# A change to a kernel

A Trainium2 kernel in raw Bass. Each change is traced through the code before it is run; then its result is given, and at the end why.

## The inputs

The reference program's inputs, by name, type and shape:

~~~text
L0_attn_x: float32 [4, 1024, 128]
L0_attn_Wqkv_w: float32 [384, 128]
L0_attn_Wqkv_b: float32 [384]
L0_attn_gn_w: float32 [128]
L0_attn_gn_b: float32 [128]
L0_attn_out_w: float32 [128, 128]
L0_attn_out_b: float32 [128]
L0_ffn_router_w: float32 [16, 128]
L0_ffn_bias: float32 [16]
L0_ffn_gate_w: float32 [16, 128, 128]
L0_ffn_up_w: float32 [16, 128, 128]
L0_ffn_down_w: float32 [16, 128, 128]
L0_ffn_sh_gate_w: float32 [128, 256]
L0_ffn_sh_up_w: float32 [128, 256]
L0_ffn_sh_down_w: float32 [256, 128]
~~~

## The kernel

This version passes the check below. Parts that the changes do not touch are left out, as marked.

~~~python
from contextlib import ExitStack
import concourse.bass as bass
from concourse import mybir
F32 = mybir.dt.float32
F32R = mybir.dt.float32r
ALU = mybir.AluOpType
ACT = mybir.ActivationFunctionType
AX = mybir.AxisListType
P = 128
HEAD = 4
EPS = 1e-5
GROUPS, PER_GROUP = 4, 4
TOP_GROUPS, TOP_K = 2, 4
ROUTED_SCALE = 2.5
SHARED = 2
BLOCK = 512
TILES = BLOCK // P
NEAR_ZERO = 2.0 ** -24
TAKEN = -2.0 ** 126
FIRSTS = (3.0e38, 2.5e38, 2.0e38, 1.5e38)
def macaron_kernel(nc, x, Wqkv_w, Wqkv_b, gn_w, gn_b, out_w, out_b, router_w, bias,
                   gate_w, up_w, down_w, sh_gate_w, sh_up_w, sh_down_w, out):
    BATCH, SEQ, D = x.shape
    E = router_w.shape[0]
    UNITS = SHARED + E
    PAIR = 2 * UNITS
    BT = SEQ // P
    NBLK = BATCH * SEQ // BLOCK
    STEPS = 2 * NBLK
    PAIRS = STEPS // 2
    LAST = PAIRS - 1
    ATT0, ATT1 = 2, BATCH + 2
    LAG = 4
    TS = 2
    SLOTS = 4
    ESEM = 4
    CSEM = 2
    AHEAD = 10
    ROUTE_OPS = 20
    CONSTS = 11
    IDENT_AT = 4
    ATT_OPS = 20
    assert D == P and BT * P == SEQ and NBLK == 2 * BATCH and E == GROUPS * PER_GROUP
    x_v = x.rearrange("b (p j) d -> b p j d", j=BT)
    out_v = out.rearrange("b (p h j) d -> b h p j d", h=2, j=TILES)
    ctx = ExitStack()
    with ctx:
        def sb(name, shape, dt=F32):
            return ctx.enter_context(nc.sbuf_tensor(name, shape, dt))
        def pb(name):
            return ctx.enter_context(nc.psum_tensor(name, [P, 512], F32))
        def sem(name):
            return ctx.enter_context(nc.semaphore(name))
        X = sb("X", [P, BATCH * BT, P])
        W_in = sb("W_in", [P, UNITS, 3, P])
        W_hi = sb("W_hi", [P, UNITS, 3, P], F32R)
        W_lo = sb("W_lo", [P, UNITS, 3, P], F32R)
        XT = sb("XT", [P, BLOCK])
        XT_hi = sb("XT_hi", [P, 2, BLOCK], F32R)
        XT_lo = sb("XT_lo", [P, 2, BLOCK], F32R)
        S = sb("S", [P, 2, BLOCK])
        T = sb("T", [P, TS, BLOCK])
        A = sb("A", [P, SLOTS, BLOCK])
        A_hi = sb("A_hi", [P, SLOTS, BLOCK], F32R)
        A_lo = sb("A_lo", [P, SLOTS, BLOCK], F32R)
        CB = sb("CB", [P, E, BLOCK])
        YT = sb("YT", [P, BLOCK])
# ... lines 68 to 73 left out
        XN = sb("XN", [P, TILES, P])
# ... lines 75 to 94 left out
        comb = sb("comb", [P, P])
        CT = sb("CT", [E * TILES, P])
        ones = sb("ones", [P, P])
        ident = sb("ident", [P, P])
        warm = sb("warm", [P, 1])
        half = sb("half", [P, BT])
        before = sb("before", [P, TILES, GROUPS, GROUPS])
# ... lines 102 to 104 left out
        RT = sb("RT", [P, E])
        ebias = sb("ebias", [P, E])
        Wq = sb("Wq", [P, P + 1])
        Wk_in = sb("Wk_in", [P, P])
        Wv_in = sb("Wv_in", [P, P])
        Wo_in = sb("Wo_in", [P, P])
# ... lines 111 to 113 left out
        bk = sb("bk", [P, 1])
        bvb = sb("bvb", [P, P])
        bob = sb("bob", [P, P])
        gw = sb("gw", [P, 1])
        gb = sb("gb", [P, 1])
# ... lines 119 to 124 left out
        XA = sb("XA", [P, BT, P + 1])
        XAT = sb("XAT", [P, BT, P])
        GS = sb("GS", [P, P + 1])
# ... lines 128 to 135 left out
        AT = sb("AT", [P, P + 1])
# ... lines 137 to 153 left out
        gateP = [pb("gateP0"), pb("gateP1")]
        upP = [pb("upP0"), pb("upP1")]
        yP = pb("yP")
        prepP = pb("prepP")
        backP = pb("backP")
        attP = pb("attP")
        combT = nc.dram_tensor("combT", [STEPS, E, BLOCK], F32, kind="Internal").ap()
        x_first, x_rest = sem("x_first"), sem("x_rest")
        w_in = [sem(f"w_in{i}") for i in range(1 + E // ESEM)]
        router_in, small_in = sem("router_in"), sem("small_in")
        ebias_in, x_second = sem("ebias_in"), sem("x_second")
        const_seq = sem("const_seq")
        w_hi_done, w_lo_done, w_lo_late = sem("w_hi_done"), sem("w_lo_done"), sem("w_lo_late")
        setup_psum, setup_sb = sem("setup_psum"), sem("setup_sb")
        gate_done, up_done, down_done = sem("gate_done"), sem("up_done"), sem("down_done")
        silu_done, mul_done = sem("silu_done"), sem("mul_done")
        gate_weighted = sem("gate_weighted")
        high_done, low_done = sem("high_done"), sem("low_done")
        y_copied, y_back, x_updated = sem("y_copied"), sem("y_back"), sem("x_updated")
        stats_seq, rstd_ready, xn_ready = sem("stats_seq"), sem("rstd_ready"), sem("xn_ready")
        xt_done, xt_hi_ready, xt_lo_ready = sem("xt_done"), sem("xt_hi_ready"), sem("xt_lo_ready")
        xt_ready = sem("xt_ready")
        logits_done, silu_route, route_seq = sem("logits_done"), sem("silu_route"), sem("route_seq")
        norm_seq = sem("norm_seq")
        z_ready, row_added = sem("z_ready"), sem("row_added")
        ct_done, ct_ready, ct_stored = sem("ct_done"), sem("ct_ready"), sem("ct_stored")
        cb_in = [sem(f"cb_in{i}") for i in range(E // CSEM)]
        stored = sem("stored")
        att_seq = sem("att_seq")
        att_pow = sem("att_pow")
# ... lines 184 to 186 left out
        attended = sem("attended")
        block = ctx.enter_context(nc.Block())
        def gate_left(step, w):
            if w < SHARED:
                return silu_done, UNITS * step + w + 1
            return gate_weighted, E * step + w - SHARED + 1
        @block.sync
        def _(sp):
            sp.dma_start(X[:, 0:TILES, :], x_v[0][:, 0:TILES, :]).then_inc(x_first, 16)
            sp.dma_start(R_in[:, :], router_w).then_inc(router_in, 16)
            sp.dma_start(ebias[:, :], bias.unsqueeze(0).broadcast_to([P, E])).then_inc(ebias_in, 16)
            for i, w in enumerate((sh_gate_w, sh_up_w)):
                sp.dma_start(W_in[:, 0:SHARED, i, :],
                             w.rearrange("d (s f) -> d s f", s=SHARED)).then_inc(w_in[0], 16)
            sp.dma_start(W_in[:, 0:SHARED, 2, :],
                         sh_down_w.rearrange("(s f) d -> f s d", s=SHARED)).then_inc(w_in[0], 16)
            for g in range(E // ESEM):
                for i, w in enumerate((gate_w, up_w, down_w)):
                    sp.dma_start(W_in[:, SHARED + g * ESEM:SHARED + (g + 1) * ESEM, i, :],
                                 w[g * ESEM:(g + 1) * ESEM].rearrange("e k m -> k e m")
                                 ).then_inc(w_in[1 + g], 16)
                if g == 0:
                    sp.dma_start(X[:, TILES:BT, :], x_v[0][:, TILES:BT, :]).then_inc(x_second, 16)
            for b in range(1, BATCH):
                sp.dma_start(X[:, b * BT:(b + 1) * BT, :], x_v[b]).then_inc(x_rest, 16)
            for dst, src in ((Wq[:, 0:P], Wqkv_w[0:P]),
                             (Wq[:, P:P + 1], Wqkv_b[0:P].unsqueeze(1)),
                             (Wk_in[:, :], Wqkv_w[P:2 * P]),
                             (Wv_in[:, :], Wqkv_w[2 * P:3 * P]),
                             (Wo_in[:, :], out_w),
                             (bk[:, :], Wqkv_b[P:2 * P].unsqueeze(1)),
                             (gw[:, :], gn_w.unsqueeze(1)),
                             (gb[:, :], gn_b.unsqueeze(1)),
                             (bvb[:, :], Wqkv_b[2 * P:3 * P].unsqueeze(0).broadcast_to([P, P])),
                             (bob[:, :], out_b.unsqueeze(0).broadcast_to([P, P]))):
                sp.dma_start(dst, src).then_inc(small_in, 16)
            def spread_weights(t, first):
                sp.wait_ge(ct_ready, t + 1)
                sp.dma_start(combT[bass.ds(t, 1)].rearrange("o e (j p) -> (o e j) p", p=P),
                             CT[:, :]).then_inc(ct_stored, 16)
                sp.wait_ge(ct_stored, 16 * (t + 1))
                for g in range(E // CSEM):
                    if not first:
                        sp.wait_ge(gate_weighted, E * (t - 1) + (g + 1) * CSEM)
                    src = combT[bass.ds(t, 1), g * CSEM:(g + 1) * CSEM, :]
                    sp.dma_start(CB[:, g * CSEM:(g + 1) * CSEM, :],
                                 src.broadcast_to([P, CSEM, BLOCK])).then_inc(cb_in[g], 16)
            def store(t):
                sp.wait_ge(x_updated, t + 1)
                blk = t - NBLK
                dst = out_v[bass.ds(blk // 2, 1), bass.ds(blk % 2, 1)]
                sp.dma_start(dst.rearrange("b h p j d -> (b h p) j d"),
                             X[:, bass.ds(blk * TILES, TILES), :]).then_inc(stored, 16)
            spread_weights(0, True)
            with sp.Fori(1, NBLK + 1) as t:
                spread_weights(t, False)
            with sp.Fori(NBLK + 1, STEPS) as t:
                spread_weights(t, False)
                store(t - 1)
            store(STEPS - 1)
            sp.wait_ge(stored, 16 * NBLK)
        @block.gpsimd
        def _(pool):
            def split_low(unit):
                pool.wait_ge(w_hi_done, unit + 1)
                pool.tensor_tensor(W_lo[:, unit, :, :], W_in[:, unit, :, :],
                                   W_hi[:, unit, :, :].bitcast(F32),
                                   ALU.subtract).then_inc(w_lo_done, 1)
            def split_activations(n, slot):
                pool.wait_ge(high_done, n + 1)
                pool.tensor_tensor(A_lo[:, slot, :], A[:, slot, :], A_hi[:, slot, :].bitcast(F32),
                                   ALU.subtract).then_inc(low_done, 1)
            def step_rstd(t):
                pool.wait_ge(stats_seq, 4 * (t + 1))
                pool.tensor_tensor(rstd[:, :], vareps[:, :], half[:, 0:TILES],
                                   ALU.pow).then_inc(rstd_ready, 1)
                pool.wait_ge(rstd_ready, 2 * t + 1)
                pool.tensor_tensor(shift[:, :], nmean[:, :], rstd[:, :], ALU.mult).then_inc(rstd_ready, 1)
            def next_low(t, q):
                pool.wait_ge(xt_hi_ready, t + 1)
                pool.tensor_tensor(XT_lo[:, q, :], XT[:, :], XT_hi[:, q, :].bitcast(F32),
                                   ALU.subtract).then_inc(xt_lo_ready, 1)
            pool.memset(ident[:, :], 0.0).then_inc(const_seq, 1)
            pool.memset(half[:, :], -0.5).then_inc(const_seq, 1)
            pool.memset(ones[:, :], 1.0).then_inc(const_seq, 1)
            pool.wait_ge(const_seq, 3)
            pool.affine_select(out=ident[:, :], in_=ident[:, :], compare_op=ALU.not_equal, fill=1.0,
                               base=0, pattern=[[-1, P]], channel_multiplier=1).then_inc(const_seq, 1)
            step_rstd(0)
            pool.memset(before[:, :, :, :], 1.0).then_inc(const_seq, 1)
            pool.memset(XA[:, :, :], 1.0).then_inc(const_seq, 1)
            pool.memset(blk1[:, :], 1.0).then_inc(const_seq, 1)
            pool.memset(Gc[:, :], 0.0).then_inc(const_seq, 1)
            pool.wait_ge(const_seq, 8)
            pool.affine_select(out=before[:, :, :, :], in_=before[:, :, :, :], compare_op=ALU.is_ge,
                               fill=0.0, base=-1, pattern=[[0, TILES], [1, GROUPS], [-1, GROUPS]],
                               channel_multiplier=0).then_inc(const_seq, 1)
            heads = blk1[:, :].rearrange("p (h c) -> p h c", c=HEAD)
            pool.affine_select(out=heads, in_=heads, compare_op=ALU.is_ge, fill=0.0, base=0,
                               pattern=[[-HEAD, P // HEAD], [0, HEAD]],
                               channel_multiplier=1).then_inc(const_seq, 1)
            pool.wait_ge(const_seq, 10)
            pool.affine_select(out=heads, in_=heads, compare_op=ALU.is_ge, fill=0.0, base=HEAD - 1,
                               pattern=[[HEAD, P // HEAD], [0, HEAD]],
                               channel_multiplier=-1).then_inc(const_seq, 1)
            def pair(p, first, attention, last):
                n = PAIR * p
                for u in range(PAIR):
                    w, s = u % UNITS, u // UNITS
                    early = first and s == 0
                    if early and u < 3:
                        split_low(2 * SHARED + 2 * u)
                        split_low(2 * SHARED + 2 * u + 1)
                    if early and w == 1:
                        step_rstd(1)
                    if w == 13 and not last:
                        step_rstd(2 * p + s + 2)
                    if w == (7 if early else 1) and not (last and s == 1):
                        next_low(2 * p + s + 1, (s + 1) % 2)
                    if attention and u == 3:
                        pool.wait_ge(att_seq, ATT_OPS * (p - ATT0) + 4)
                        pool.tensor_tensor(arstd[:, :], avar[:, :], half[:, :],
                                           ALU.pow).then_inc(att_pow, 1)
                        pool.wait_ge(att_pow, 3 * (p - ATT0) + 1)
                        pool.tensor_tensor(ashift[:, :], anmean[:, :], arstd[:, :],
                                           ALU.mult).then_inc(att_pow, 1)
                    if attention and u == 27:
                        pool.wait_ge(att_seq, ATT_OPS * (p - ATT0) + 15)
                        pool.tensor_tensor(grstd[:, :], gvar[:, :], half[:, 0:1],
                                           ALU.pow).then_inc(att_pow, 1)
                    if not (first and u == 0):
                        split_activations(n + u - 1, (u - 1) % SLOTS)
# ... lines 319 to 331 left out
        def _(pe):
            def product(dst, hi_w, lo_w, hi_x, lo_x, start, stop):
                pe.matmul(dst, hi_w, hi_x, start=start, stop=False)
                pe.matmul(dst, lo_w, hi_x, start=False, stop=False)
                return pe.matmul(dst, hi_w, lo_x, start=False, stop=stop)
            def down(n, u, t):
                w = u % UNITS
                if w == 0 and not (isinstance(t, int) and t == 0):
                    pe.wait_ge(y_copied, t)
                pe.wait_ge(low_done, n + u + 1)
                product(yP[:, :], W_hi[:, w, 2, :], W_lo[:, w, 2, :], A_hi[:, u % SLOTS, :],
                        A_lo[:, u % SLOTS, :], w == 0, w == UNITS - 1).then_inc(down_done, 1)
            def transpose_back(t):
                pe.wait_ge(y_copied, t + 1)
                for j in range(TILES):
                    mm = pe.transpose(backP[:, j * P:(j + 1) * P], YT[:, j * P:(j + 1) * P], ident[:, :])
                mm.then_inc(y_back, 1)
            def transpose_next(t):
                pe.wait_ge(xn_ready, 2 * (t + 1))
                if not (isinstance(t, int) and t == 0):
                    pe.wait_ge(ct_ready, t)
                for j in range(TILES):
                    mm = pe.transpose(prepP[:, j * P:(j + 1) * P], XN[:, j, :], ident[:, :])
                mm.then_inc(xt_done, 1)
            def logits(t):
                pe.wait_ge(xt_ready, t + 1)
                for j in range(TILES):
                    mm = pe.matmul(prepP[:, j * E:(j + 1) * E], XT[:, j * P:(j + 1) * P], RT[:, :],
                                   start=True, stop=True)
                mm.then_inc(logits_done, 1)
            def transpose_weights(t):
                pe.wait_ge(route_seq, ROUTE_OPS * (t + 1))
                pe.transpose(prepP[:, 0:P], comb[:, :], ident[:, :]).then_inc(ct_done, 1)
            def attention_stage(u, b):
                v = ATT_OPS * b
                if u == 9:
                    pe.wait_ge(xa_ready, b + 1)
                    for j in range(BT):
                        mm = pe.matmul(attP[:, 0:P + 1], XA[:, j, 0:P], XA[:, j, :],
                                       start=(j == 0), stop=(j == BT - 1))
                    mm.then_inc(att_pe, 1)
                if u in (9, 12):
                    g = (u - 9) // 3
                    if g == 0:
                        pe.wait_ge(x_updated, 2 * (b + ATT0))
                    else:
                        pe.wait_ge(att_act, 6 * b + 2)
                    for j in range(TILES):
                        mm = pe.transpose(backP[:, j * P:(j + 1) * P], XA[:, g * TILES + j, 0:P], ident[:, :])
                    mm.then_inc(att_pe, 1)
                if u == 13:
                    pe.wait_ge(att_act, 6 * b + 1)
                    pe.wait_ge(att_seq, v + 5)
                    pe.matmul(attP[:, 0:P], GS[:, 0:P], WvT[:, :], start=True, stop=True)
                    pe.matmul(attP[:, P:2 * P], s_row[:, :], WvT[:, :], start=True, stop=True)
                    pe.matmul(attP[:, 2 * P:3 * P], s_row[:, :], ident[:, :],
                              start=True, stop=True).then_inc(att_pe, 1)
                if u == 16:
                    pe.wait_ge(att_seq, v + 8)
                    pe.matmul(attP[:, 0:P], WkT[:, :], P1[:, :], start=True, stop=True).then_inc(att_pe, 1)
                if u == 18:
                    pe.wait_ge(att_seq, v + 10)
                    pe.matmul(attP[:, 0:P + 1], Mm[:, :], Wq[:, :], start=True, stop=True)
                    pe.matmul(attP[:, 2 * P:3 * P], Wq[:, 0:P], Mm[:, :],
                              start=True, stop=True).then_inc(att_pe, 1)
                if u == 20:
                    pe.wait_ge(att_act, 6 * b + 5)
                    pe.matmul(attP[:, 0:P + 1], Am[:, :], Gc[:, :], start=True, stop=True).then_inc(att_pe, 1)
                if u == 23:
                    pe.wait_ge(att_seq, v + 12)
                    pe.matmul(attP[:, 2 * P:2 * P + 1], blkm[:, :], chmean[:, :],
                              start=True, stop=True).then_inc(att_pe, 1)
                if u == 26:
                    pe.wait_ge(att_seq, v + 14)
                    pe.matmul(attP[:, 3 * P:3 * P + 1], blkm[:, :], dev2[:, :],
                              start=True, stop=True).then_inc(att_pe, 1)
                if u == 31:
                    pe.wait_ge(att_seq, v + 19)
                    pe.matmul(attP[:, 0:P], ATs[:, :], WoT[:, :], start=True, stop=True)
                    pe.matmul(attP[:, P:2 * P], zb[:, :], WoT[:, :], start=True, stop=True).then_inc(att_pe, 1)
                if u == 34:
                    pe.wait_ge(att_act, 6 * b + 6)
                    pe.wait_ge(att_seq, v + 20)
                    pe.wait_ge(x_updated, 2 * (b + ATT0) + 1)
                    for g, bank in enumerate((attP, backP)):
                        for j in range(TILES):
                            mm = pe.matmul(bank[:, j * P:(j + 1) * P], XAT[:, g * TILES + j, :], Bm[:, :],
                                           start=True, stop=True)
                        mm.then_inc(att_pe, 1)
            def pair(p, first, attention, last, after=False):
                n, t0 = PAIR * p, 2 * p
                for u in range(PAIR + (LAG if last else 0)):
                    w, s = u % UNITS, u // UNITS
                    if u < PAIR:
                        if first and u < UNITS:
                            if u < AHEAD:
                                pe.wait_ge(w_lo_done, u + 1)
                            else:
                                pe.wait_ge(w_lo_late, u + 1 - AHEAD)
                        if w == 0:
                            pe.wait_ge(xt_lo_ready, t0 + s + 1)
                        left = gate_left(t0 + (u - 2) // UNITS, (u - 2) % UNITS)
                        for i, (dst, done, left) in enumerate(((gateP[u % 2], gate_done, left),
                                                               (upP[u % 2], up_done, (mul_done, n + u - 1)))):
                            if not (first and u < 2):
                                pe.wait_ge(*left)
                            product(dst[:, :], W_hi[:, w, i, :], W_lo[:, w, i, :], XT_hi[:, s, :],
                                    XT_lo[:, s, :], True, True).then_inc(done, 1)
                    if not (first and u < LAG):
                        down(n, u - LAG, t0 + (u - LAG) // UNITS)
                    if w == 6 and not (first and s == 0):
                        if attention and s == 1:
                            pe.wait_ge(att_act, 6 * (p - ATT0) + 3)
                        if s == 0 and after:
                            pe.wait_ge(attended, 2 * (p - ATT0 + 1))
                        transpose_back(t0 + s - 1)
                    if first and u == 1:
                        transpose_weights(0)
                    if first and u == 6:
                        pe.wait_ge(small_in, 16 * 10)
                        for i, matrix in enumerate((Wk_in, Wv_in, Wo_in)):
                            mm = pe.transpose(attP[:, i * P:(i + 1) * P], matrix[:, :], ident[:, :])
                        mm.then_inc(setup_psum, 1)
                    early = first and s == 0
                    if early and w == 5:
                        transpose_next(1)
                    if not (last and s >= 1):
                        if w == (7 if early else 1):
                            logits(t0 + s + 1)
                        if w == (16 if early else 11):
                            transpose_weights(t0 + s + 1)
                    if w == 17 and not last:
                        transpose_next(t0 + s + 2)
                    if attention:
                        attention_stage(u, p - ATT0)
            pe.wait_ge(const_seq, IDENT_AT)
            pe.wait_ge(router_in, 16)
            pe.transpose(attP[:, 3 * P:3 * P + E], R_in[:, :], ident[0:E, 0:E]).then_inc(setup_psum, 1)
            transpose_next(0)
            pe.wait_ge(setup_sb, 1)
# ... lines 472 to 482 left out
        def _(act):
            def split_high(unit):
                if unit == 0:
                    act.wait_ge(w_in[0], 48)
                if unit >= SHARED and (unit - SHARED) % ESEM == 0:
                    act.wait_ge(w_in[1 + (unit - SHARED) // ESEM], 48)
                act.copy(W_hi[:, unit, :, :], W_in[:, unit, :, :]).then_inc(w_hi_done, 1)
            def copy_y(t):
                act.wait_ge(down_done, UNITS * (t + 1))
                act.copy(YT[:, :], yP[:, :]).then_inc(y_copied, 1)
            def normalise(t, blk, part):
                act.wait_ge(rstd_ready, 2 * (t + 1))
                for j in range(part * TILES // 2, (part + 1) * TILES // 2):
                    ins = act.activation(XN[:, j, :], X[:, bass.ds(blk * TILES + j, 1), :]
                                         .rearrange("p o d -> p (o d)"), ACT.Identity,
                                         scale=rstd[:, j:j + 1], bias=shift[:, j:j + 1])
                ins.then_inc(xn_ready, 1)
            def next_high(t, q):
                act.wait_ge(xt_ready, t + 1)
                act.copy(XT_hi[:, q, :], XT[:, :]).then_inc(xt_hi_ready, 1)
            def route_silu(t):
                act.wait_ge(route_seq, ROUTE_OPS * t + 2)
                act.activation(sil[:, :, :], lg[:, :, :], ACT.Silu).then_inc(silu_route, 1)
            def copy_weights(t):
                act.wait_ge(ct_done, t + 1)
                if not (isinstance(t, int) and t == 0):
                    act.wait_ge(ct_stored, 16 * t)
                act.copy(CT[:, :], prepP[0:E * TILES, 0:P]).then_inc(ct_ready, 1)
            def attention_stage(u, b):
                if 4 <= u < 8:
                    if u == 4:
                        act.wait_ge(att_pow, 3 * b + 2)
                    for j in range(2 * (u - 4), 2 * (u - 3)):
                        ins = act.activation(XA[:, j, 0:P], X[:, bass.ds(b * BT + j, 1), :]
                                             .rearrange("p o d -> p (o d)"), ACT.Identity,
                                             scale=arstd[:, j:j + 1], bias=ashift[:, j:j + 1])
                    if u == 7:
                        ins.then_inc(xa_ready, 1)
                if u == 10:
                    act.wait_ge(att_pe, 12 * b + 1)
                    act.copy(GS[:, :], attP[:, 0:P + 1]).then_inc(att_act, 1)
                if u in (10, 13):
                    g = (u - 10) // 3
                    act.wait_ge(att_pe, 12 * b + 2 + g)
                    act.copy(XAT[:, g * TILES:(g + 1) * TILES, :], backP[:, :]).then_inc(att_act, 1)
                if u == 19:
                    act.wait_ge(att_pe, 12 * b + 6)
                    act.copy(AT[:, :], attP[:, 0:P + 1]).then_inc(att_act, 1)
                    act.copy(Am[:, :], attP[:, 2 * P:3 * P]).then_inc(att_act, 1)
                if u == 32:
                    act.wait_ge(att_pe, 12 * b + 10)
                    act.copy(Bm[:, :], attP[:, 0:P]).then_inc(att_act, 1)
            def pair(p, first, attention, last):
                n, t0 = PAIR * p, 2 * p
                for u in range(PAIR + (LAG + 1 if last else 0)):
                    w, s = u % UNITS, u // UNITS
                    if w == LAG and not (first and s == 0):
                        copy_y(t0 + s - 1)
                    if u < PAIR:
                        act.wait_ge(gate_done, n + u + 1)
                        if w < SHARED:
                            if not (first and u < 2):
                                act.wait_ge(mul_done, n + u - 1)
                            dst = S[:, u % 2, :]
                        else:
                            dst = gateP[u % 2][:, :]
                        act.activation(dst, gateP[u % 2][:, :], ACT.Silu).then_inc(silu_done, 1)
                    if first and u == 1:
                        copy_weights(0)
                    if first and u == 7:
                        act.wait_ge(setup_psum, 2)
                        for i, matrix in enumerate((WkT, WvT, WoT)):
                            act.copy(matrix[:, :], attP[:, i * P:(i + 1) * P]).then_inc(setup_sb, 1)
                    if first and u + AHEAD < UNITS:
                        split_high(u + AHEAD)
                    if u <= PAIR and not (first and u == 0):
                        v = u - 1
                        act.wait_ge(mul_done, n + v + 1)
                        if not (first and v < SLOTS):
                            act.wait_ge(down_done, n + v + 1 - SLOTS)
                        act.copy(A_hi[:, v % SLOTS, :], A[:, v % SLOTS, :]).then_inc(high_done, 1)
                    early = first and s == 0
                    if early and w in (2, 3):
                        normalise(1, 1, w - 2)
                    if not (last and s >= 1):
                        if w == (6 if early else 0):
                            next_high(t0 + s + 1, (s + 1) % 2)
                        if w == (9 if early else 3):
                            route_silu(t0 + s + 1)
                        if w == (17 if early else 12):
                            copy_weights(t0 + s + 1)
                    if w in (14, 16) and not last:
                        normalise(t0 + s + 2, 2 * ((p + 1) % BATCH) + s, w // 2 - 7)
                    if attention:
                        attention_stage(u, p - ATT0)
            act.wait_ge(const_seq, 2)
            act.activation(warm[:, :], half[:, 0:1], ACT.Silu)
            normalise(0, 0, 0)
            normalise(0, 0, 1)
            act.wait_ge(setup_psum, 1)
            act.copy(RT[:, :], attP[:, 3 * P:3 * P + E]).then_inc(setup_sb, 1)
            next_high(0, 0)
            for unit in range(SHARED):
                split_high(unit)
            route_silu(0)
            for unit in range(SHARED, AHEAD):
                split_high(unit)
            pair(0, True, False, False)
            for p in range(1, ATT0):
# ... lines 592 to 598 left out
        def _(dve):
            def merge_stats(seq, base, halves, nmean_out, var_out, tmp):
                dve.wait_ge(seq, base + 1)
                dve.tensor_tensor(tmp[:, 0, :], halves[:, :, 1], halves[:, :, 4], ALU.add)
                dve.tensor_tensor(tmp[:, 1, :], halves[:, :, 1], halves[:, :, 4], ALU.subtract)
                dve.tensor_tensor(tmp[:, 2, :], halves[:, :, 2], halves[:, :, 5], ALU.add).then_inc(seq, 1)
                dve.wait_ge(seq, base + 2)
                dve.tensor_scalar(nmean_out, tmp[:, 0, :], -0.5, None, ALU.mult)
                dve.scalar_tensor_tensor(tmp[:, 3, :], tmp[:, 1, :], 0.25, tmp[:, 1, :], ALU.mult, ALU.mult)
                dve.tensor_scalar(tmp[:, 4, :], tmp[:, 2, :], 1.0 / P, EPS, ALU.mult,
                                  ALU.add).then_inc(seq, 1)
                dve.wait_ge(seq, base + 3)
                dve.tensor_tensor(var_out, tmp[:, 3, :], tmp[:, 4, :], ALU.add).then_inc(seq, 1)
            def split_low(unit):
                dve.wait_ge(w_hi_done, unit + 1)
                dve.tensor_tensor(W_lo[:, unit, :, :], W_in[:, unit, :, :],
                                  W_hi[:, unit, :, :].bitcast(F32), ALU.subtract).then_inc(w_lo_late, 1)
            def stats(t, blk):
                for j in range(TILES):
                    ins = dve.bn_stats(bst[:, j, :], X[:, bass.ds(blk * TILES + j, 1), :]
                                       .rearrange("p o d -> p (o d)"))
                ins.then_inc(stats_seq, 1)
                merge_stats(stats_seq, 4 * t, bst, nmean[:, :], vareps[:, :], parts)
            def next_full(t):
                dve.wait_ge(xt_done, t + 1)
                if not (isinstance(t, int) and t == 0):
                    dve.wait_ge(xt_lo_ready, t)
                dve.tensor_copy(XT[:, :], prepP[:, :]).then_inc(xt_ready, 1)
# ... lines 627 to 710 left out
            def residual(t, blk):
                dve.wait_ge(y_back, t + 1)
                xb = X[:, bass.ds(blk * TILES, TILES), :].rearrange("p j d -> p (j d)")
                dve.scalar_tensor_tensor(xb, backP[:, :], 0.5, xb, ALU.mult,
                                         ALU.add).then_inc(x_updated, 1)
# ... lines 716 to 796 left out
                        dve.tensor_tensor(xb, bank[:, :], xb, ALU.add).then_inc(attended, 1)
            def weight(t, u, w):
                e = w - SHARED
                if e % CSEM == 0:
                    dve.wait_ge(cb_in[e // CSEM], 16 * (t + 1))
                dve.tensor_tensor(T[:, u % TS, :], gateP[u % 2][:, :], CB[:, e, :],
                                  ALU.mult).then_inc(gate_weighted, 1)
            def pair(p, first, attention, last):
                n, t0 = PAIR * p, 2 * p
                for u in range(PAIR):
                    w, s = u % UNITS, u // UNITS
                    early = first and s == 0
                    if w in ((13, 14) if early else (7, 8)) and not (last and s == 1):
                        dve.wait_ge(route_seq, ROUTE_OPS * (t0 + s + 1) + (16 if w in (7, 13) else 17))
                    dve.wait_ge(silu_done, n + u + 1)
                    if w < SHARED:
                        gated = S[:, u % 2, :]
                    else:
                        weight(t0 + s, u, w)
                        gated = T[:, u % TS, :]
                        dve.wait_ge(gate_weighted, E * (t0 + s) + w - SHARED + 1)
                    dve.wait_ge(up_done, n + u + 1)
                    if not (first and u < SLOTS):
                        dve.wait_ge(low_done, n + u + 1 - SLOTS)
                    dve.tensor_tensor(A[:, u % SLOTS, :], upP[u % 2][:, :], gated,
                                      ALU.mult).then_inc(mul_done, 1)
                    if w == 7 and not (first and s == 0):
                        residual(t0 + s - 1, 2 * ((p - 1 + s) % BATCH) + (1 - s))
                    if early and w == 0:
                        dve.wait_ge(x_second, 16)
                        stats(1, 1)
                    if not (last and s == 1):
                        at = 6 if early else 0
                        if w == at:
                            next_full(t0 + s + 1)
                        if at + 2 <= w < at + 10:
                            route(t0 + s + 1, w - at - 2)
                    if w == 12 and not last:
                        if early:
                            dve.wait_ge(x_rest, 16 * (BATCH - 1))
                        dve.wait_ge(mul_done, n + u + 1)
                        stats(t0 + s + 2, 2 * ((p + 1) % BATCH) + s)
                    if first and u + AHEAD < UNITS:
                        split_low(u + AHEAD)
                    if first and u == PAIR - 1:
                        dve.tensor_scalar(blkm[:, :], blk1[:, :], 1.0 / HEAD, None,
                                          ALU.mult).then_inc(attended, 2)
                    if attention:
                        attention_stage(u, p - ATT0)
            dve.memset(comb[:, :], 0.0)
            for i, first_value in enumerate(FIRSTS):
                dve.memset(masked[:, :, i], first_value)
            dve.wait_ge(x_first, 16)
            stats(0, 0)
            next_full(0)
            dve.wait_ge(xt_hi_ready, 1)
            dve.tensor_tensor(XT_lo[:, 0, :], XT[:, :], XT_hi[:, 0, :].bitcast(F32),
                              ALU.subtract).then_inc(xt_lo_ready, 1)
            dve.wait_ge(ebias_in, 16)
            dve.wait_ge(const_seq, CONSTS)
            for part in range(8):
                if part in (5, 6):
                    dve.wait_ge(route_seq, 16 if part == 5 else 17)
                route(0, part)
            pair(0, True, False, False)
# ... lines 862 to 869 left out
_INS = ["L0_attn_x", "L0_attn_Wqkv_w", "L0_attn_Wqkv_b", "L0_attn_gn_w", "L0_attn_gn_b",
        "L0_attn_out_w", "L0_attn_out_b", "L0_ffn_router_w", "L0_ffn_bias", "L0_ffn_gate_w",
        "L0_ffn_up_w", "L0_ffn_down_w", "L0_ffn_sh_gate_w", "L0_ffn_sh_up_w", "L0_ffn_sh_down_w"]
_OUTS = [((4, 1024, 128), "float32")]
def kernel(**inputs):
# ... lines 875 to 880 left out
    for name in _INS:
        a = _np.ascontiguousarray(inputs[name])
        arrays[f"in_{name}_dram"] = a
        args.append(nc.dram_tensor(f"in_{name}_dram", a.shape, _mybir.dt.from_np(a.dtype), kind="ExternalInput").ap())
    for i, (shape, dtype) in enumerate(_OUTS):
        dt = _mybir.dt.from_np(_np.dtype(dtype))
        args.append(nc.dram_tensor(f"out_{i}_dram", shape, dt, kind="ExternalOutput").ap())
# ... lines 888 to 892 left out
~~~

## The check

Each version is built for the chip and then run in the instruction-level simulator with its race detector on. The run must end, and the outputs must be finite and agree with the reference within bounds. A version can fail by a data race, a semaphore race, a deadlock, NaN or inf, wrong values, a read of memory that it has not written, or a refusal by the build. The simulator fills memory that was never written with NaN and refuses most reads of bytes that still belong to an earlier tile. The race detector takes semaphore waits and drains, with what follows from them, as order. Queue order serves between TensorE's matmuls and transposes, except in the row-tile case below; on another engine it does not order a compute instruction's write after an earlier compute instruction's read, whatever the distance. It also counts as data races, when nothing orders them, two engines on one PSUM bank and 32-partition quadrant, reads included; two matmuls from different row tiles of one tiling mode into one bank and quadrant; and two Pool instructions in which different Q7 cores both read or both write the same 16 partitions, the cores being counted from each operand's start partition. A wait on an engine's compute instruction covers its earlier compute instructions. Most reads of SBUF or PSUM bytes last written under another tensor's name are refused, padding included.

## Change 1, to the kernel above

~~~diff
--- before.py
+++ after.py
@@ -36,6 +36,8 @@
     ESEM = 4
     CSEM = 2
     AHEAD = 10
+    SPREAD = 4
+    WARM, FILL = 15, 10
     ROUTE_OPS = 20
     CONSTS = 11
     IDENT_AT = 4
@@ -177,6 +179,7 @@
         norm_seq = sem("norm_seq")
         z_ready, row_added = sem("z_ready"), sem("row_added")
         ct_done, ct_ready, ct_stored = sem("ct_done"), sem("ct_ready"), sem("ct_stored")
+        spread_done = sem("spread_done")
         cb_in = [sem(f"cb_in{i}") for i in range(E // CSEM)]
         stored = sem("stored")
         att_seq = sem("att_seq")
@@ -195,6 +198,7 @@
             sp.dma_start(X[:, 0:TILES, :], x_v[0][:, 0:TILES, :]).then_inc(x_first, 16)
             sp.dma_start(R_in[:, :], router_w).then_inc(router_in, 16)
             sp.dma_start(ebias[:, :], bias.unsqueeze(0).broadcast_to([P, E])).then_inc(ebias_in, 16)
+            sp.dma_start(X[:, TILES:BT, :], x_v[0][:, TILES:BT, :]).then_inc(x_second, 16)
             for i, w in enumerate((sh_gate_w, sh_up_w)):
                 sp.dma_start(W_in[:, 0:SHARED, i, :],
                              w.rearrange("d (s f) -> d s f", s=SHARED)).then_inc(w_in[0], 16)
@@ -205,27 +209,22 @@
                     sp.dma_start(W_in[:, SHARED + g * ESEM:SHARED + (g + 1) * ESEM, i, :],
                                  w[g * ESEM:(g + 1) * ESEM].rearrange("e k m -> k e m")
                                  ).then_inc(w_in[1 + g], 16)
-                if g == 0:
-                    sp.dma_start(X[:, TILES:BT, :], x_v[0][:, TILES:BT, :]).then_inc(x_second, 16)
-            for b in range(1, BATCH):
-                sp.dma_start(X[:, b * BT:(b + 1) * BT, :], x_v[b]).then_inc(x_rest, 16)
-            for dst, src in ((Wq[:, 0:P], Wqkv_w[0:P]),
-                             (Wq[:, P:P + 1], Wqkv_b[0:P].unsqueeze(1)),
-                             (Wk_in[:, :], Wqkv_w[P:2 * P]),
-                             (Wv_in[:, :], Wqkv_w[2 * P:3 * P]),
-                             (Wo_in[:, :], out_w),
-                             (bk[:, :], Wqkv_b[P:2 * P].unsqueeze(1)),
-                             (gw[:, :], gn_w.unsqueeze(1)),
-                             (gb[:, :], gn_b.unsqueeze(1)),
-                             (bvb[:, :], Wqkv_b[2 * P:3 * P].unsqueeze(0).broadcast_to([P, P])),
-                             (bob[:, :], out_b.unsqueeze(0).broadcast_to([P, P]))):
-                sp.dma_start(dst, src).then_inc(small_in, 16)
+            small = ((Wq[:, 0:P], Wqkv_w[0:P]),
+                        (Wq[:, P:P + 1], Wqkv_b[0:P].unsqueeze(1)),
+                        (Wk_in[:, :], Wqkv_w[P:2 * P]),
+                        (Wv_in[:, :], Wqkv_w[2 * P:3 * P]),
+                        (Wo_in[:, :], out_w),
+                        (bk[:, :], Wqkv_b[P:2 * P].unsqueeze(1)),
+                        (gw[:, :], gn_w.unsqueeze(1)),
+                        (gb[:, :], gn_b.unsqueeze(1)),
+                        (bvb[:, :], Wqkv_b[2 * P:3 * P].unsqueeze(0).broadcast_to([P, P])),
+                        (bob[:, :], out_b.unsqueeze(0).broadcast_to([P, P])))
             def spread_weights(t, first):
                 sp.wait_ge(ct_ready, t + 1)
                 sp.dma_start(combT[bass.ds(t, 1)].rearrange("o e (j p) -> (o e j) p", p=P),
                              CT[:, :]).then_inc(ct_stored, 16)
                 sp.wait_ge(ct_stored, 16 * (t + 1))
-                for g in range(E // CSEM):
+                for g in range(SPREAD // CSEM if first else 0, E // CSEM):
                     if not first:
                         sp.wait_ge(gate_weighted, E * (t - 1) + (g + 1) * CSEM)
                     src = combT[bass.ds(t, 1), g * CSEM:(g + 1) * CSEM, :]
@@ -238,6 +237,10 @@
                 sp.dma_start(dst.rearrange("b h p j d -> (b h p) j d"),
                              X[:, bass.ds(blk * TILES, TILES), :]).then_inc(stored, 16)
             spread_weights(0, True)
+            for b in range(1, BATCH):
+                sp.dma_start(X[:, b * BT:(b + 1) * BT, :], x_v[b]).then_inc(x_rest, 16)
+            for dst, src in small:
+                sp.dma_start(dst, src).then_inc(small_in, 16)
             with sp.Fori(1, NBLK + 1) as t:
                 spread_weights(t, False)
             with sp.Fori(NBLK + 1, STEPS) as t:
@@ -272,12 +275,10 @@
             pool.wait_ge(const_seq, 3)
             pool.affine_select(out=ident[:, :], in_=ident[:, :], compare_op=ALU.not_equal, fill=1.0,
                                base=0, pattern=[[-1, P]], channel_multiplier=1).then_inc(const_seq, 1)
-            step_rstd(0)
             pool.memset(before[:, :, :, :], 1.0).then_inc(const_seq, 1)
-            pool.memset(XA[:, :, :], 1.0).then_inc(const_seq, 1)
             pool.memset(blk1[:, :], 1.0).then_inc(const_seq, 1)
             pool.memset(Gc[:, :], 0.0).then_inc(const_seq, 1)
-            pool.wait_ge(const_seq, 8)
+            pool.wait_ge(const_seq, 7)
             pool.affine_select(out=before[:, :, :, :], in_=before[:, :, :, :], compare_op=ALU.is_ge,
                                fill=0.0, base=-1, pattern=[[0, TILES], [1, GROUPS], [-1, GROUPS]],
                                channel_multiplier=0).then_inc(const_seq, 1)
@@ -285,20 +286,21 @@
             pool.affine_select(out=heads, in_=heads, compare_op=ALU.is_ge, fill=0.0, base=0,
                                pattern=[[-HEAD, P // HEAD], [0, HEAD]],
                                channel_multiplier=1).then_inc(const_seq, 1)
-            pool.wait_ge(const_seq, 10)
+            pool.wait_ge(const_seq, 9)
             pool.affine_select(out=heads, in_=heads, compare_op=ALU.is_ge, fill=0.0, base=HEAD - 1,
                                pattern=[[HEAD, P // HEAD], [0, HEAD]],
                                channel_multiplier=-1).then_inc(const_seq, 1)
+            step_rstd(0)
+            pool.memset(XA[:, :, :], 1.0).then_inc(const_seq, 1)
+            pool.wait_ge(xn_ready, 2)
+            step_rstd(1)
             def pair(p, first, attention, last):
                 n = PAIR * p
                 for u in range(PAIR):
                     w, s = u % UNITS, u // UNITS
                     early = first and s == 0
-                    if early and u < 3:
-                        split_low(2 * SHARED + 2 * u)
-                        split_low(2 * SHARED + 2 * u + 1)
-                    if early and w == 1:
-                        step_rstd(1)
+                    if early and u < AHEAD - 2 * SHARED:
+                        split_low(2 * SHARED + u)
                     if w == 13 and not last:
                         step_rstd(2 * p + s + 2)
                     if w == (7 if early else 1) and not (last and s == 1):
@@ -418,10 +420,45 @@
                             mm = pe.matmul(bank[:, j * P:(j + 1) * P], XAT[:, g * TILES + j, :], Bm[:, :],
                                            start=True, stop=True)
                         mm.then_inc(att_pe, 1)
+            def spread(e):
+                for j in range(TILES):
+                    c = e * TILES + j
+                    mm = pe.transpose((backP, attP)[e % 2][:, j * P:(j + 1) * P],
+                                      comb[:, c:c + 1].broadcast_to([P, P]), ident[:, :])
+                mm.then_inc(spread_done, 1)
+            def keep_busy(count):
+                for _ in range(count):
+                    pe.matmul(yP[:, 0:P], ones[:, :], ones[:, :], start=True, stop=True)
+            def first_units():
+                for u in range(4):
+                    pe.wait_ge(w_lo_done, u + 1)
+                    if u == 0:
+                        pe.wait_ge(xt_lo_ready, 1)
+                    if u >= 2:
+                        pe.wait_ge(silu_done, u - 1)
+                    product(gateP[u % 2][:, :], W_hi[:, u, 0, :], W_lo[:, u, 0, :], XT_hi[:, 0, :],
+                            XT_lo[:, 0, :], True, True).then_inc(gate_done, 1)
+                    if u < 2:
+                        product(upP[u % 2][:, :], W_hi[:, u, 1, :], W_lo[:, u, 1, :], XT_hi[:, 0, :],
+                                XT_lo[:, 0, :], True, True).then_inc(up_done, 1)
+                keep_busy(FILL)
+                pe.wait_ge(route_seq, ROUTE_OPS)
+                spread(0)
+                spread(1)
+                transpose_weights(0)
+                for u in (2, 3):
+                    pe.wait_ge(mul_done, u - 1)
+                    product(upP[u % 2][:, :], W_hi[:, u, 1, :], W_lo[:, u, 1, :], XT_hi[:, 0, :],
+                            XT_lo[:, 0, :], True, True).then_inc(up_done, 1)
             def pair(p, first, attention, last, after=False):
                 n, t0 = PAIR * p, 2 * p
-                for u in range(PAIR + (LAG if last else 0)):
+                if first:
+                    first_units()
+                for u in range(4 if first else 0, PAIR + (LAG if last else 0)):
                     w, s = u % UNITS, u // UNITS
+                    if first and SHARED + 2 <= u < SHARED + SPREAD:
+                        pe.wait_ge(gate_weighted, u - SHARED - 1)
+                        spread(u - SHARED)
                     if u < PAIR:
                         if first and u < UNITS:
                             if u < AHEAD:
@@ -433,11 +470,10 @@
                         left = gate_left(t0 + (u - 2) // UNITS, (u - 2) % UNITS)
                         for i, (dst, done, left) in enumerate(((gateP[u % 2], gate_done, left),
                                                                (upP[u % 2], up_done, (mul_done, n + u - 1)))):
-                            if not (first and u < 2):
-                                pe.wait_ge(*left)
+                            pe.wait_ge(*left)
                             product(dst[:, :], W_hi[:, w, i, :], W_lo[:, w, i, :], XT_hi[:, s, :],
                                     XT_lo[:, s, :], True, True).then_inc(done, 1)
-                    if not (first and u < LAG):
+                    if u >= LAG or not first:
                         down(n, u - LAG, t0 + (u - LAG) // UNITS)
                     if w == 6 and not (first and s == 0):
                         if attention and s == 1:
@@ -445,9 +481,7 @@
                         if s == 0 and after:
                             pe.wait_ge(attended, 2 * (p - ATT0 + 1))
                         transpose_back(t0 + s - 1)
-                    if first and u == 1:
-                        transpose_weights(0)
-                    if first and u == 6:
+                    if first and u == 20:
                         pe.wait_ge(small_in, 16 * 10)
                         for i, matrix in enumerate((Wk_in, Wv_in, Wo_in)):
                             mm = pe.transpose(attP[:, i * P:(i + 1) * P], matrix[:, :], ident[:, :])
@@ -465,6 +499,7 @@
                     if attention:
                         attention_stage(u, p - ATT0)
             pe.wait_ge(const_seq, IDENT_AT)
+            keep_busy(WARM)
             pe.wait_ge(router_in, 16)
             pe.transpose(attP[:, 3 * P:3 * P + E], R_in[:, :], ident[0:E, 0:E]).then_inc(setup_psum, 1)
             transpose_next(0)
@@ -532,6 +567,11 @@
                 if u == 32:
                     act.wait_ge(att_pe, 12 * b + 10)
                     act.copy(Bm[:, :], attP[:, 0:P]).then_inc(att_act, 1)
+            def round_high(n, v, filled):
+                act.wait_ge(mul_done, n + v + 1)
+                if filled:
+                    act.wait_ge(down_done, n + v + 1 - SLOTS)
+                act.copy(A_hi[:, v % SLOTS, :], A[:, v % SLOTS, :]).then_inc(high_done, 1)
             def pair(p, first, attention, last):
                 n, t0 = PAIR * p, 2 * p
                 for u in range(PAIR + (LAG + 1 if last else 0)):
@@ -548,19 +588,21 @@
                             dst = gateP[u % 2][:, :]
                         act.activation(dst, gateP[u % 2][:, :], ACT.Silu).then_inc(silu_done, 1)
                     if first and u == 1:
-                        copy_weights(0)
-                    if first and u == 7:
+                        for unit in range(AHEAD - 4, AHEAD):
+                            split_high(unit)
+                    if first and u == 20:
                         act.wait_ge(setup_psum, 2)
                         for i, matrix in enumerate((WkT, WvT, WoT)):
                             act.copy(matrix[:, :], attP[:, i * P:(i + 1) * P]).then_inc(setup_sb, 1)
-                    if first and u + AHEAD < UNITS:
-                        split_high(u + AHEAD)
-                    if u <= PAIR and not (first and u == 0):
-                        v = u - 1
-                        act.wait_ge(mul_done, n + v + 1)
-                        if not (first and v < SLOTS):
-                            act.wait_ge(down_done, n + v + 1 - SLOTS)
-                        act.copy(A_hi[:, v % SLOTS, :], A[:, v % SLOTS, :]).then_inc(high_done, 1)
+                    if first and 4 <= u and u - 4 + AHEAD < UNITS:
+                        split_high(u - 4 + AHEAD)
+                    if first and u in (3, 4):
+                        if u == 3:
+                            copy_weights(0)
+                        for v in (2 * u - 6, 2 * u - 5):
+                            round_high(n, v, False)
+                    elif u <= PAIR and not (first and u < 5):
+                        round_high(n, u - 1, not (first and u - 1 < SLOTS))
                     early = first and s == 0
                     if early and w in (2, 3):
                         normalise(1, 1, w - 2)
@@ -581,11 +623,13 @@
             normalise(0, 0, 1)
             act.wait_ge(setup_psum, 1)
             act.copy(RT[:, :], attP[:, 3 * P:3 * P + E]).then_inc(setup_sb, 1)
-            next_high(0, 0)
             for unit in range(SHARED):
                 split_high(unit)
+            next_high(0, 0)
+            for unit in range(SHARED, 4):
+                split_high(unit)
             route_silu(0)
-            for unit in range(SHARED, AHEAD):
+            for unit in range(4, AHEAD - 4):
                 split_high(unit)
             pair(0, True, False, False)
             for p in range(1, ATT0):
@@ -797,9 +841,14 @@
                         dve.tensor_tensor(xb, bank[:, :], xb, ALU.add).then_inc(attended, 1)
             def weight(t, u, w):
                 e = w - SHARED
-                if e % CSEM == 0:
-                    dve.wait_ge(cb_in[e // CSEM], 16 * (t + 1))
-                dve.tensor_tensor(T[:, u % TS, :], gateP[u % 2][:, :], CB[:, e, :],
+                weights = CB[:, e, :]
+                if isinstance(t, int) and t == 0 and e < SPREAD:
+                    dve.wait_ge(spread_done, e + 1)
+                    weights = (backP, attP)[e % 2][:, :]
+                elif e % CSEM == 0:
+                    loads = t if e < SPREAD else t + 1
+                    dve.wait_ge(cb_in[e // CSEM], 16 * loads)
+                dve.tensor_tensor(T[:, u % TS, :], gateP[u % 2][:, :], weights,
                                   ALU.mult).then_inc(gate_weighted, 1)
             def pair(p, first, attention, last):
                 n, t0 = PAIR * p, 2 * p
@@ -822,9 +871,6 @@
                                       ALU.mult).then_inc(mul_done, 1)
                     if w == 7 and not (first and s == 0):
                         residual(t0 + s - 1, 2 * ((p - 1 + s) % BATCH) + (1 - s))
-                    if early and w == 0:
-                        dve.wait_ge(x_second, 16)
-                        stats(1, 1)
                     if not (last and s == 1):
                         at = 6 if early else 0
                         if w == at:
@@ -836,8 +882,8 @@
                             dve.wait_ge(x_rest, 16 * (BATCH - 1))
                         dve.wait_ge(mul_done, n + u + 1)
                         stats(t0 + s + 2, 2 * ((p + 1) % BATCH) + s)
-                    if first and u + AHEAD < UNITS:
-                        split_low(u + AHEAD)
+                    if first and 2 <= u and u - 2 + AHEAD < UNITS:
+                        split_low(u - 2 + AHEAD)
                     if first and u == PAIR - 1:
                         dve.tensor_scalar(blkm[:, :], blk1[:, :], 1.0 / HEAD, None,
                                           ALU.mult).then_inc(attended, 2)
@@ -848,6 +894,9 @@
                 dve.memset(masked[:, :, i], first_value)
             dve.wait_ge(x_first, 16)
             stats(0, 0)
+            dve.wait_ge(x_second, 16)
+            dve.wait_ge(rstd_ready, 2)
+            stats(1, 1)
             next_full(0)
             dve.wait_ge(xt_hi_ready, 1)
             dve.tensor_tensor(XT_lo[:, 0, :], XT[:, :], XT_hi[:, 0, :].bitcast(F32),
~~~

### Trace

1. The hunks, in order.
 - New constants SPREAD=4, WARM=15, FILL=10, and a new semaphore spread_done.
 - SP: the x_second load moves up. The x_rest and small_in loads move behind spread_weights(0). The first spread skips cb_in[0] and cb_in[1].
 - Pool: step_rstd(0) and the XA memset move behind the affine_selects, and const_seq waits become 7 and 9. step_rstd(1) runs before the pair, behind xn_ready 2. split_low(4+u) goes one per unit.
 - PE: spread() into backP/attP, keep_busy() into yP, and first_units(). The loop starts at 4. Matrix transposes move to u=20.
 - ACT: round_high is added. The split_high schedule becomes 0..5 before the pair, 6..9 at u=1, then u+6 from u=4. copy_weights(0) goes to u=3.
 - DVE: weight() reads PSUM weights for the first four experts of t=0. stats(1,1) moves before next_full(0). split_low(u+8) runs from u=2.

2. SP and cb_in. For t=0 groups 0 and 1 are skipped, so at step t those two semaphores hold 16·t. `loads = t if e < SPREAD else t + 1` gives 16 at t=1 for e=0 and 32 for e=4. The counts agree. At t=1 the CB load waits `gate_weighted, E*(t-1)+(g+1)*CSEM`, which only protects unused bytes for groups 0 and 1. Matched.

3. Late loads. x_rest and small_in are issued after ct_stored 16. Their consumers are DVE w=12 and PE u=20. ct_ready 1 comes from ACT u=3, which needs neither load. No cycle here.

4. Pool constants. Increments: ident 1, half 2, ones 3, ident select 4, before 5, blk1 6, Gc 7, before select 8, heads 9, heads 10, XA 11. Wait 7 covers the memsets of before and blk1, wait 9 covers the first heads select, and CONSTS = 11 still matches. IDENT_AT = 4 also covers `ones`, which keep_busy reads.

5. Does the early step 1 overwrite statistics still in use? DVE waits rstd_ready 2 before stats(1,1), so Pool has read nmean and vareps. That wait also implies stats_seq 4, covering DVE's own reads of bst and parts. Pool waits xn_ready 2 before rewriting rstd and shift, so ACT's normalise(0) is finished. Ordered.

6. Layout of spread. The transpose of comb column c broadcast to 128 columns gives out[m, n] = comb[n, c] with c = 4e + j. That equals CB[:, e, j*P+n], since CT rows are (e j). The values fit. Banks: e=0 backP, e=1 attP; spread(2) at u=4 waits gate_weighted 1, spread(3) at u=5 waits gate_weighted 2. RT's read of attP finished before `pe.wait_ge(setup_sb, 1)`. yP's junk is overwritten by down at w=0 with start=True.

7. Operand legality in weight(). `dve.tensor_tensor(T[...], gateP[u % 2][:, :], weights, ALU.mult)` now has weights = backP or attP for e=0..3. ACT also puts its Silu for these units in gateP. Both tensor inputs are therefore in PSUM. The Trainium skill's PSUM page says a VectorE instruction may take at most one tensor input from PSUM, and that the chip reads the second as zeros and reports no error. This is a real fault for units 2..5 of step 0. By that page it need not stop anything; whether the builder checks it is not shown.

8. Do the first units progress? PE gate 0 and 1, up 0 and 1. Gate 2 waits silu_done 1, gate 3 waits silu_done 2. Then route_seq 20, which DVE reaches before its pair with route_silu(0) issued by ACT before its pair. Then spread_done 2, ct_done 1, and up 2, 3 behind mul_done 1, 2. DVE u=0, 1 need silu 1, 2 and up 1, 2. ACT u=3 does copy_weights(0) and rounds 0, 1. Progress holds to here. W_lo units 0..3 are presumably split in the left-out Pool lines.

9. The split schedules, by hand. ACT's w_hi_done: 6 before the pair, 10 after u=1, 11 after u=4 (unit 10), 12 after u=5 (unit 11), 13 after u=6 (unit 12), 14 only at u=7 (unit 13). DVE's `split_low(u - 2 + AHEAD)`: u=2 needs w_hi_done 11, u=3 needs 12, u=4 needs 13, u=5 needs 14. DVE therefore trails ACT so that its u=5 cannot end before ACT's u=7 copy. Does any ACT wait before u=7 need DVE beyond u=5?
 - ACT u=4: gate_done 5, rounds 2 and 3 up to mul_done 4. DVE u=3 issues that multiply after split_low(10), which ACT u=4 enabled before its rounds. Passes.
 - ACT u=5: gate_done 6 needs gate_weighted 2, given. split_high(11), then mul_done 5 from DVE u=4. Passes.
 - ACT u=6: gate_done 7 needs gate_weighted 3, from DVE u=4. split_high(12), then round_high(5) needs mul_done 6 from DVE u=5, before its split. Passes.
 - Still ACT u=6: `if w == (6 if early else 0): next_high(t0 + s + 1, ...)`, which begins `act.wait_ge(xt_ready, 2)`.

10. Who raises xt_ready to 2? Only next_full increments it. next_full(0) gives 1, and next_full(1) is at `at = 6 if early else 0`, i.e. DVE u=6. DVE is in order and must first leave u=5, whose last act is split_low(13) with `dve.wait_ge(w_hi_done, 14)`. The 14th increment is ACT split_high(13) at u=7, behind next_high at u=6. The cycle is ACT u=6 → DVE u=6 → DVE u=5 → ACT u=7 → ACT u=6. In the old schedule both engines used u+AHEAD, so DVE u=5 needed unit 15, which ACT gave at its own u=5.

11. Could another source break the cycle? Pool's split_low and PE only read w_hi's results, and only split_high increments w_hi_done. The left-out DVE lines hold route and attention, and next_full's definition is printed in full. PE would meanwhile stop at logits(1) in u=7, also waiting on xt_ready 2. The stall is independent of timing.

12. Weighing. The lag of four in ACT against two in DVE closes a wait cycle on every schedule within the first 8 units, before any output is stored. The double PSUM operand is a second fault, which would give wrong weighted gates if the run reached the outputs, or a refusal if the builder checks it. The forecast is a deadlock, with the refusal as the main alternative.

Verdict before the run: it deadlocks (chance of passing: 3 in 100).

### Result

The version was refused by the build.

~~~text
AssertionError: tensor_tensor: in0 and in1 cannot both be in PSUM; an instruction reads at most one non-scalar input from PSUM (copy one to SBUF first)
  line 642, in macaron_kernel: @block.vector
  line 910, in _: pair(0, True, False, False)
  line 864, in pair: weight(t0 + s, u, w)
  line 851, in weight: dve.tensor_tensor(T[:, u % TS, :], gateP[u % 2][:, :], weights,
~~~

## Trying a fix

Step 7 found it: the refused `in0` and `in1` at line 851 are `gateP` and `weights`, which is `backP` or `attP` for experts 0 to 3 of step 0. One must come from SBUF. Step 10's wait cycle lies behind it and is mended too.

~~~diff
--- before.py
+++ after.py
@@ -581,5 +581,5 @@
                     if u < PAIR:
                         act.wait_ge(gate_done, n + u + 1)
-                        if w < SHARED:
+                        if w < SHARED or (first and u < SHARED + SPREAD):
                             if not (first and u < 2):
                                 act.wait_ge(mul_done, n + u - 1)
@@ -842,12 +842,12 @@
             def weight(t, u, w):
                 e = w - SHARED
-                weights = CB[:, e, :]
+                gate, weights = gateP[u % 2][:, :], CB[:, e, :]
                 if isinstance(t, int) and t == 0 and e < SPREAD:
                     dve.wait_ge(spread_done, e + 1)
-                    weights = (backP, attP)[e % 2][:, :]
+                    gate, weights = S[:, u % 2, :], (backP, attP)[e % 2][:, :]
                 elif e % CSEM == 0:
                     loads = t if e < SPREAD else t + 1
                     dve.wait_ge(cb_in[e // CSEM], 16 * loads)
-                dve.tensor_tensor(T[:, u % TS, :], gateP[u % 2][:, :], weights,
+                dve.tensor_tensor(T[:, u % TS, :], gate, weights,
                                   ALU.mult).then_inc(gate_weighted, 1)
             def pair(p, first, attention, last):
@@ -883,6 +883,6 @@
                         dve.wait_ge(mul_done, n + u + 1)
                         stats(t0 + s + 2, 2 * ((p + 1) % BATCH) + s)
-                    if first and 2 <= u and u - 2 + AHEAD < UNITS:
-                        split_low(u - 2 + AHEAD)
+                    if first and 4 <= u and u - 4 + AHEAD < UNITS:
+                        split_low(u - 4 + AHEAD)
                     if first and u == PAIR - 1:
                         dve.tensor_scalar(blkm[:, :], blk1[:, :], 1.0 / HEAD, None,
~~~

Silu of units 2 to 5 now lands in `S`, so each multiply reads one PSUM tensor. Each reuse of `S` waits `mul_done` u - 1, which DVE reaches without later ACT work. DVE u=5 now needs only `w_hi_done` 12, given at ACT u=5, so `next_full(1)` can run. PE unit 10 gets its low half from DVE u=4. Left-out lines and an unseen race around the early PSUM spreads are the remaining risk. Chance of passing: 85 in 100.

The patched version passed the check.

The pass confirms the three hunks together. No run tested the `split_low` hunk alone, so step 10's cycle rests on the recount, and the patched version was not run on a chip. The patch cures the fault. It gives up DVE's two-unit lead in `split_low`, and ACT now waits `mul_done` before four more Silus; at units 4 and 5 `gate_weighted` would protect `S`. Moving ACT's `split_high` earlier is the other place to mend.

## Why change 1 failed

The rule that decides the case is on the Trainium skill's PSUM page: a VectorE instruction may take at most one tensor input from PSUM. The builder enforces it. Before the change the second input was `CB[:, e, :]`, in SBUF.

The second fault, which no run reached, is one of order: an in-order engine must not wait for an increment that another engine gives only after it has waited for the first engine's later work. Before the change both engines split unit `u + AHEAD`.

On a chip. The build refuses this version, so no program exists and nothing reaches a chip.

The trace in hindsight. Step 7 found the cause, then set it aside with "whether the builder checks it is not shown", and step 12 ranked a run-time stall above it. A stall can be met only by a program that has been built. An operand pair that a documented rule forbids, plain from the `pb(...)` declarations, should have ranked first.

The stall of steps 9 to 11 holds on a recount, though not run. The patched version does not have it: DVE now splits with the same lag as ACT.

To carry over. When a change moves a tensor input of a VectorE instruction into PSUM, check where its other tensor input lies; a pointer scalar does not count. Rank two PSUM inputs as a likely build refusal, ahead of any deadlock that only a run could meet.
